# A change to a kernel

A Trainium2 kernel in raw Bass. Each change is traced through the code before it is run; then its result is given, and at the end why.

## The inputs

The reference program's inputs, by name, type and shape:

~~~text
r_dense_features: float32 [2048, 128]
ids: int32 [2048, 26]
tbl_0: float32 [1250, 128]
tbl_1: float32 [1250, 128]
tbl_2: float32 [1250, 128]
tbl_3: float32 [12500, 128]
tbl_4: float32 [12500, 128]
tbl_5: float32 [12500, 128]
tbl_6: float32 [1000, 128]
tbl_7: float32 [12500, 128]
tbl_8: float32 [125000, 128]
tbl_9: float32 [1000, 128]
tbl_10: float32 [1000, 128]
tbl_11: float32 [1250, 128]
tbl_12: float32 [1000, 128]
tbl_13: float32 [1250, 128]
tbl_14: float32 [1000, 128]
tbl_15: float32 [1000, 128]
tbl_16: float32 [1000, 128]
tbl_17: float32 [12500, 128]
tbl_18: float32 [1000, 128]
tbl_19: float32 [1250, 128]
tbl_20: float32 [1250, 128]
tbl_21: float32 [12500, 128]
tbl_22: float32 [12500, 128]
tbl_23: float32 [12500, 128]
tbl_24: float32 [1000, 128]
tbl_25: float32 [1000, 128]
W_top1: float32 [607, 512]
b_top1: float32 [512]
W_top2: float32 [512, 256]
b_top2: float32 [256]
W_top3: float32 [256, 1]
~~~

## The kernel

This version passes the check below.

~~~python
from contextlib import ExitStack
import numpy as np
import concourse.bass as bass
from concourse import mybir
P = 128
QUAD = 32
TILES = 2
CHUNK = 4
GROUP = 4
GROUPS_PER_UNIT = 16
ROWS_AT_MOST = 1024
SLOTS = 4
ON_CHIP = (14, 15, 16, 24, 25)
DMA = 16
CHUNK_VECTORS = [[0, 1, 2, 3], [4, 5, 6, 7], [8, 9, 10, 11], [17, 18, 19, 20], [21, 22, 23], [12, 13, 26]]
DOT_BLOCKS = {0: (0, 1), 1: (2, 3)}
STEPS = [("look up", 2), ("place", 2), ("layer 1", 0), ("build", 4), ("look up", 3), ("place", 3), ("layer 1", 1),
         ("look up", 4), ("place", 4), ("layer 1", 2), ("transpose 0", 0), ("transpose 0", 1), ("layer 1", 3),
         ("transpose 0", 2), ("build next", 0), ("layer 1", 4), ("transpose 0", 3), ("layer 1", 5),
         ("transpose 0", 4), ("transpose 0", 5), ("build next", 1), ("layer 1", 6), ("gram", 0),
         ("transpose 1", 0), ("transpose 1", 1), ("layer 1", 7), ("transpose 1", 2), ("transpose 1", 3),
         ("gram", 1), ("transpose 1", 4), ("transpose 1", 5), ("split", 0), ("layer 2", 0), ("layer 2", 1),
         ("gram", 2), ("look up next", 0), ("gram", 3), ("place next", 0), ("build next", 2), ("split", 1),
         ("layer 2", 2), ("layer 2", 3), ("look up next", 1), ("place next", 1), ("build next", 3), ("layer 3", 0)]
FIRST_STEPS = [("look up", 2), ("place", 2), ("build", 4), ("look up", 3), ("place", 3), ("look up", 4), ("place", 4),
               ("transpose 0", 0), ("transpose 0", 1), ("transpose 0", 2), ("transpose 0", 3), ("transpose 0", 4),
               ("transpose 0", 5), ("build next", 0), ("gram", 0), ("gram", 1), ("transpose 1", 0), ("transpose 1", 1),
               ("transpose 1", 2), ("transpose 1", 3), ("transpose 1", 4), ("transpose 1", 5), ("split", 0),
               ("build next", 1), ("gram", 2), ("look up next", 0), ("gram", 3), ("place next", 0), ("build next", 2),
               ("split", 1), ("look up next", 1), ("place next", 1), ("build next", 3)]
LAST_STEPS = [("look up", 2), ("place", 2), ("layer 1", 0), ("build", 4), ("look up", 3), ("place", 3), ("layer 1", 1),
              ("look up", 4), ("place", 4), ("layer 1", 2), ("transpose 0", 0), ("transpose 0", 1), ("layer 1", 3),
              ("transpose 0", 2), ("layer 1", 4), ("transpose 0", 3), ("layer 1", 5), ("transpose 0", 4),
              ("transpose 0", 5), ("layer 1", 6), ("gram", 0), ("layer 1", 7), ("transpose 1", 0), ("transpose 1", 1),
              ("gram", 1), ("transpose 1", 2), ("transpose 1", 3), ("layer 2", 0), ("layer 2", 1), ("transpose 1", 4),
              ("transpose 1", 5), ("split", 0), ("gram", 2), ("layer 2", 2), ("layer 2", 3), ("gram", 3),
              ("layer 3", 0), ("split", 1)]
SPLIT_WEIGHTS_AFTER = ("gram", 0)
WEIGHT_PARTS = 4
def runs_of(vectors):
    runs = []
    for n, v in enumerate(vectors):
        if runs and v == runs[-1][0] + runs[-1][1]:
            runs[-1][1] += 1
        else:
            runs.append([v, 1, n])
    return runs
def dlrm_tower(nc, table, dense, ids, ids_t, W1, b1, W2, b2, W3, out):
    fp32, fp32r, int32 = mybir.dt.float32, mybir.dt.float32r, mybir.dt.int32
    ALU, ACT = mybir.AluOpType, mybir.ActivationFunctionType
    B, F = ids.shape
    D = dense.shape[1]
    N1, N2 = W2.shape
    V = F + 1
    KT = -(-F // 4)
    last_rows = (F - 4 * (KT - 1)) * QUAD
    NS = P * TILES
    PAIRS = B // NS
    UNITS = P // (GROUP * GROUPS_PER_UNIT)
    GRAM_ROWS = P - (QUAD - V)
    C1, C2 = N1 // P, N2 // P
    first_pair_row = D + F
    last_dense_row = first_pair_row + F * (F - 1) // 2
    WEIGHT_DMAS = 6 + (F - 1) + 4
    gathers_of = [[f for f in chunk if f != F] for chunk in CHUNK_VECTORS]
    gathered = sum(gathers_of, [])
    G, X = len(gathered), len(ON_CHIP)
    TR = table[ON_CHIP[0]].shape[0]
    M = ROWS_AT_MOST // P
    TP = TR // M
    assert all(table[f].shape[0] == TR for f in ON_CHIP) and TP * M == TR
    CHUNKS = len(CHUNK_VECTORS)
    assert sorted(gathered + [*ON_CHIP]) == list(range(F))
    ahead = [("look up", n) for kind, n in STEPS if kind == "look up next"]
    fills = ahead + [step for step in STEPS if step[0] in ("look up", "transpose 0", "transpose 1")]
    FILLS = len(fills)
    assert FILLS == X + 2 * CHUNKS
    def fill_no(p, kind, n):
        at = p * FILLS + fills.index(("look up" if kind == "place" else kind, n))
        return at % 2, at // 2
    def last_fill(p, h, b):
        kinds = (f"transpose {h}", "look up")
        return max(fill_no(p, *fill)[1] for fill in fills if fill[0] in kinds and fill_no(p, *fill)[0] == b)
    with ExitStack() as ctx:
        def sb(name, shape, dt=fp32):
            return ctx.enter_context(nc.sbuf_tensor(name, shape, dt))
        def sem(name):
            return ctx.enter_context(nc.semaphore(name))
        ids_sb = sb("ids_sb", [P, SLOTS, F], int32)
        rows = sb("rows", [P, SLOTS, G, D])
        dense_rows = sb("dense_rows", [P, TILES, D])
        ids_wide = sb("ids_wide", [TP, X, NS], int32)
        row_id = sb("row_id", [TP, M], int32)
        onehot = sb("onehot", [TP, 2, M, NS], fp32r)
        table_hi = sb("table_hi", [TP, X, M, D], fp32r)
        table_lo = sb("table_lo", [TP, X, M, D], fp32r)
        vecs = sb("vecs", [D, NS, QUAD])
        dots = sb("dots", [P, KT + 1, NS])
        dots_hi = sb("dots_hi", [P, KT + 1, NS], fp32r)
        dots_lo = sb("dots_lo", [P, KT + 1, NS], fp32r)
        h1 = sb("h1", [P, C1, NS])
        h2 = sb("h2", [P, C2, NS])
        y = sb("y", [QUAD + 1, PAIRS // 2, NS])
        w1_hi = sb("w1_hi", [P, KT + 1, N1], fp32r)
        w1_lo = sb("w1_lo", [P, KT + 1, N1], fp32r)
        w2 = sb("w2", [P, C1, N2])
        w3 = sb("w3", [P, C2])
        bias1 = sb("bias1", [P, C1])
        bias2 = sb("bias2", [P, C2])
        ident = sb("ident", [P, P])
        staging = [place[0:TP].rearrange(flat)[:, s * M * D:(s + 1) * M * D]
                   for place, flat, tables in ((dots, "p k s -> p (k s)", 2), (vecs, "p s v -> p (s v)", X - 2))
                   for s in range(tables)]
        w1 = rows[:, 2:4].rearrange("p s g d -> p (s g d)")[:, 0:(KT + 2) * N1].rearrange("p (k n) -> p k n", n=N1)
        weight_parts = [slice(k, k + (KT + 1) // WEIGHT_PARTS) for k in range(0, KT + 1, (KT + 1) // WEIGHT_PARTS)]
        fill_ps = [ctx.enter_context(nc.psum_tensor(f"fill_ps{b}", [P, CHUNK, P], fp32)) for b in range(2)]
        gram_ps = ctx.enter_context(nc.psum_tensor("gram_ps", [P, GROUPS_PER_UNIT, P], fp32))
        mlp_ps = [ctx.enter_context(nc.psum_tensor(f"mlp_ps{b}", [P, 2, NS], fp32)) for b in range(2)]
        looked_up = [fill_ps[b][:].rearrange("d v s -> d (v s)")[:, 0:NS] for b in range(2)]
        ids_landed = [sem(f"ids_landed{s}") for s in range(SLOTS)]
        dense_landed = [sem(f"dense_landed{h}") for h in range(TILES)]
        rows_landed = [[sem(f"rows_landed{s}_{n}") for n in range(CHUNKS)] for s in range(SLOTS)]
        gathers_begun = sem("gathers_begun")
        ids_wide_landed = sem("ids_wide_landed")
        table_landed = [sem(f"table_landed{x}") for x in range(X)]
        table_hi_ready = sem("table_hi_ready")
        table_lo_ready = sem("table_lo_ready")
        weights_landed = sem("weights_landed")
        w1_zeroed = sem("w1_zeroed")
        w1_summed = sem("w1_summed")
        w1_hi_ready = sem("w1_hi_ready")
        w1_lo_ready = sem("w1_lo_ready")
        ident_zeroed = sem("ident_zeroed")
        ident_ready = sem("ident_ready")
        row_id_ready = sem("row_id_ready")
        pads_zeroed = sem("pads_zeroed")
        onehot_ready = sem("onehot_ready")
        filled = [sem(f"filled{b}") for b in range(2)]
        moved = [sem(f"moved{b}") for b in range(2)]
        gram_ready = sem("gram_ready")
        dots_moved = [sem(f"dots_moved{e}") for e in range(2)]
        split_hi = sem("split_hi")
        split_lo = sem("split_lo")
        dots_padded = sem("dots_padded")
        layer1_ready = sem("layer1_ready")
        h1_ready = sem("h1_ready")
        layer2_ready = sem("layer2_ready")
        h2_ready = sem("h2_ready")
        y_ps_ready = sem("y_ps_ready")
        y_moved = sem("y_moved")
        out_written = sem("out_written")
        ids_of = ids.rearrange("(q s p) f -> q s p f", s=SLOTS, p=P)
        dense_of = dense.rearrange("(i h p) d -> i h p d", h=TILES, p=P)
        def run_pairs(engine, pair):
            pair(0, 0, first=True)
            with engine.Fori(0, PAIRS // 2 - 1) as q:
                pair(q, 1)
                pair(q + 1, 0)
            pair(PAIRS // 2 - 1, 1, last=True)
        def before(q, p):
            return (q, 0) if p else (q - 1, 1)
        def after(q, p):
            return (q + 1, 0) if p else (q, 1)
        def steps(q, p, first, last):
            for kind, n in FIRST_STEPS if first else LAST_STEPS if last else STEPS:
                if kind.startswith("layer"):
                    if not first:
                        yield kind, n, *before(q, p)
                elif kind.endswith("next"):
                    if not last:
                        yield kind[:-5], n, *after(q, p)
                else:
                    yield kind, n, q, p
        def move_fill(copy, b, kind, n):
            if kind == "place":
                return copy(vecs[:, :, ON_CHIP[n]], looked_up[b])
            h = int(kind[-1])
            for f, m, at in runs_of(CHUNK_VECTORS[n]):
                last = copy(vecs[:, h * P:(h + 1) * P, f:f + m].rearrange("d s v -> d v s"), fill_ps[b][:, at:at + m, :])
                if f + m == V:
                    last = copy(dots[:, KT, h * P:(h + 1) * P], fill_ps[b][:, at + m - 1, :])
            return last
        def move_dots(copy, blocks, h, u):
            at = h * P + u * GROUP * GROUPS_PER_UNIT
            for s in blocks:
                for r in range(4):
                    n = len(range(r, F, 4))
                    last = copy(
                        dots[r * QUAD:(r + 1) * QUAD, 0:n, at + s:at + GROUP * GROUPS_PER_UNIT:GROUP]
                        .rearrange("f k g -> f g k"),
                        gram_ps[s * QUAD:(s + 1) * QUAD, :, s * F + r:(s + 1) * F:4])
            return last
        block = ctx.enter_context(nc.Block())
        @block.sync
        def _(sp):
            for s in range(SLOTS):
                sp.dma_start(ids_sb[:, s, :], ids_of[0, s]).then_inc(ids_landed[s], DMA)
                if s < TILES:
                    sp.dma_start(dense_rows[:, s, :], dense_of[0, s]).then_inc(dense_landed[s], DMA)
                if s < 2:
                    sp.dma_start(staging[s], table[ON_CHIP[s]].rearrange("(p m) d -> p (m d)", m=M)).then_inc(table_landed[s], DMA)
            sp.dma_start(ids_wide[:], ids_t[:, 0:NS].partition_broadcast(TP)).then_inc(ids_wide_landed, DMA)
            for x in range(2, X):
                sp.dma_start(staging[x], table[ON_CHIP[x]].rearrange("(p m) d -> p (m d)", m=M)).then_inc(table_landed[x], DMA)
            sp.dma_start(w1[:, KT, :], W1[0:D, :]).then_inc(weights_landed, DMA)
            sp.dma_start(w1[:, KT + 1, :], W1[last_dense_row:last_dense_row + D, :]).then_inc(weights_landed, DMA)
            sp.dma_start(w2[:], W2.rearrange("(c p) n -> p c n", p=P)).then_inc(weights_landed, DMA)
            sp.dma_start(w3[:], W3.rearrange("(c p) o -> p (c o)", p=P), allow_slow_non_contiguous=True).then_inc(weights_landed, DMA)
            sp.dma_start(bias1[:], b1.rearrange("(c p) -> p c", p=P), allow_slow_non_contiguous=True).then_inc(weights_landed, DMA)
            sp.dma_start(bias2[:], b2.rearrange("(c p) -> p c", p=P), allow_slow_non_contiguous=True).then_inc(weights_landed, DMA)
            sp.wait_ge(w1_zeroed, 1)
            row = first_pair_row
            for g in range(F - 1):
                at, n = (g % 4) * QUAD, F - 1 - g
                sp.dma_start(w1[at + g + 1:at + F, g // 4, :], W1[row:row + n, :]).then_inc(weights_landed, DMA)
                row += n
            for r in range(4):
                at, n = r * QUAD + F, len(range(r, F, 4))
                sp.dma_start(w1[at:at + 1, 0:n, :],
                              W1[D + r:D + F:4, :].rearrange("(o k) n -> o k n", o=1)).then_inc(weights_landed, DMA)
            def load_pair(i, p, q_of_slots):
                if q_of_slots is not None:
                    for s in (2 * p, 2 * p + 1):
                        b, no = fill_no(p, f"transpose {s % 2}", CHUNKS - 1)
                        sp.wait_ge(filled[b], (q_of_slots - 1) * FILLS + (no + 1))
                        sp.dma_start(ids_sb[:, s, :], ids_of[bass.ds(q_of_slots, 1), s].rearrange("o p f -> (o p) f")).then_inc(ids_landed[s], DMA)
                sp.wait_ge(onehot_ready, i * X)
                cols = ids_t[:, i * NS:(i + 1) * NS] if isinstance(i, int) else ids_t[:, bass.ds(i * NS, NS)]
                sp.dma_start(ids_wide[:], cols.partition_broadcast(TP)).then_inc(ids_wide_landed, DMA)
                for h in range(TILES):
                    (q, pp) = (0, 0) if isinstance(i, int) else before(q_of_slots, p)
                    b, no = fill_no(pp, f"transpose {h}", CHUNKS - 1)
                    sp.wait_ge(filled[b], q * FILLS + (no + 1))
                    tile = dense_of[i, h] if isinstance(i, int) else dense_of[bass.ds(i, 1), h].rearrange("o p d -> (o p) d")
                    sp.dma_start(dense_rows[:, h, :], tile).then_inc(dense_landed[h], DMA)
            load_pair(1, 1, None)
            with sp.Fori(1, PAIRS // 2) as q:
                for p in range(2):
                    load_pair(2 * q + p, p, q)
            sp.wait_ge(y_moved, PAIRS)
            out_of = out.rearrange("(q p s) o -> p (o q) s", p=2, s=NS)
            for p in range(2):
                sp.dma_start(out_of[p:p + 1], y[p * QUAD:p * QUAD + 1]).then_inc(out_written, DMA)
            sp.wait_ge(out_written, 2 * DMA)
        @block.gpsimd
        def _(pool):
            nc.gpsimd.memset(ident[:], 0.0).then_inc(ident_zeroed, 1)
            pool.wait_ge(ident_zeroed, 1)
            nc.gpsimd.affine_select(out=ident[:], in_=ident[:], compare_op=ALU.not_equal, fill=1.0,
                                    base=0, pattern=[[-1, P]], channel_multiplier=1).then_inc(ident_ready, 1)
            nc.gpsimd.iota(row_id[:], pattern=[[1, M]], base=0, channel_multiplier=M).then_inc(row_id_ready, 1)
            def gather(s):
                for n in range(CHUNKS):
                    for f in gathers_of[n]:
                        nc.gpsimd.indirect_dma_start(
                            out=rows[:, s, gathered.index(f), :], out_offset=None, in_=table[f],
                            in_offset=bass.IndirectOffsetOnAxis(ap=ids_sb[:, s, f:f + 1], axis=0),
                        ).then_inc(rows_landed[s][n], DMA)
            for s in range(SLOTS):
                if s == 2:
                    pool.wait_ge(w1_lo_ready, WEIGHT_PARTS)
                pool.wait_ge(ids_landed[s], DMA)
                gather(s)
            with pool.Fori(1, PAIRS // 2) as q:
                for s in range(SLOTS):
                    pool.wait_ge(ids_landed[s], (q + 1) * DMA)
                    b, no = fill_no(s // 2, f"transpose {s % 2}", CHUNKS - 1)
                    pool.wait_ge(filled[b], (q - 1) * FILLS + (no + 1))
                    pool.sem_inc(gathers_begun, 1)
                    gather(s)
        @block.scalar
        def _(act):
            def copy(out_ap, in_ap):
                return nc.scalar.activation(out_ap, in_ap, ACT.Copy)
            def relu1(q, p, b):
                act.wait_ge(layer1_ready, (2 * q + p) * 2 + (b + 1))
                for c in (2 * b, 2 * b + 1):
                    last = nc.scalar.activation(h1[:, c, :], mlp_ps[b][:, c % 2, :], ACT.Relu, bias=bias1[:, c:c + 1])
                last.then_inc(h1_ready, 1)
            def relu2(q, p, m):
                act.wait_ge(layer2_ready, (2 * q + p) * C2 + (m + 1))
                nc.scalar.activation(h2[:, m, :], mlp_ps[m][:, 0, :], ACT.Relu, bias=bias2[:, m:m + 1]).then_inc(h2_ready, 1)
            def split(q, p, h):
                for e in range(2):
                    act.wait_ge(dots_moved[e], (2 * q + p) * (TILES * UNITS) + ((h + 1) * UNITS))
                tile = slice(h * P, (h + 1) * P)
                copy(dots_hi[:, :, tile], dots[:, :, tile]).then_inc(split_hi, 1)
            def place(q, p, kind, n):
                b, no = fill_no(p, kind, n)
                if b == 1:
                    act.wait_ge(filled[1], q * FILLS + (no + 1))
                    move_fill(copy, 1, kind, n).then_inc(moved[1], 1)
            def pair(i, h, first=False, last=False):
                for kind, n, q, p in steps(i, h, first, last):
                    if kind.startswith("transpose") or kind == "place":
                        place(q, p, kind, n)
                    elif kind == "gram":
                        act.wait_ge(gram_ready, (2 * q + p) * (TILES * UNITS) + (n + 1))
                        move_dots(copy, DOT_BLOCKS[1], n // UNITS, n % UNITS).then_inc(dots_moved[1], 1)
                    elif kind == "split":
                        split(q, p, n)
                    elif kind == "layer 1" and n % 4 == 3:
                        relu1(q, p, n // 4)
                    elif kind == "layer 2" and n % 2:
                        relu2(q, p, n // 2)
                    if first and (kind, n) == SPLIT_WEIGHTS_AFTER:
                        act.wait_ge(w1_summed, 1)
                        for part in weight_parts:
                            copy(w1_hi[:, part], w1[:, part]).then_inc(w1_hi_ready, 1)
            for x in range(X):
                act.wait_ge(table_landed[x], DMA)
                copy(table_hi[:, x].rearrange("p m d -> p (m d)"), staging[x]).then_inc(table_hi_ready, 1)
            act.wait_ge(table_lo_ready, X)
            for _, n in ahead:
                place(0, 0, "place", n)
            run_pairs(act, pair)
            for b in range(2):
                relu1(PAIRS // 2 - 1, 1, b)
            for m in range(C2):
                relu2(PAIRS // 2 - 1, 1, m)
        @block.vector
        def _(dve):
            def build_onehot(q, p, x):
                if x >= 2:
                    b, no = fill_no(p, "look up", x - 2)
                    dve.wait_ge(filled[b], q * FILLS + (no + 1))
                nc.vector.tensor_tensor(
                    onehot[:, x % 2], ids_wide[:, x, :].unsqueeze(1).to_broadcast([TP, M, NS]),
                    row_id[:].unsqueeze(2).to_broadcast([TP, M, NS]), ALU.is_equal).then_inc(onehot_ready, 1)
            def move_y(q, p):
                dve.wait_ge(y_ps_ready, 2 * q + (p + 1))
                to = y[p * QUAD:p * QUAD + 1, q, :] if isinstance(q, int) else \
                    y[p * QUAD:p * QUAD + 1, bass.ds(q, 1), :].rearrange("o q s -> o (q s)")
                nc.vector.tensor_scalar(to, mlp_ps[1][0:1, 1, :], 1.0, None, ALU.mult).then_inc(y_moved, 1)
            def split(q, p, h):
                dve.wait_ge(split_hi, (2 * q + p) * TILES + (h + 1))
                tile = slice(h * P, (h + 1) * P)
                nc.vector.tensor_tensor(dots_lo[:, :, tile], dots[:, :, tile], dots_hi[:, :, tile].bitcast(fp32),
                                        ALU.subtract).then_inc(split_lo, 1)
            def place(q, p, kind, n):
                b, no = fill_no(p, kind, n)
                if b == 0:
                    dve.wait_ge(filled[0], q * FILLS + (no + 1))
                    move_fill(nc.vector.tensor_copy, 0, kind, n).then_inc(moved[0], 1)
            def pair(i, h, first=False, last=False):
                for kind, n, q, p in steps(i, h, first, last):
                    if kind.startswith("transpose") or kind == "place":
                        place(q, p, kind, n)
                    elif kind == "gram":
                        dve.wait_ge(gram_ready, (2 * q + p) * (TILES * UNITS) + (n + 1))
                        move_dots(nc.vector.tensor_copy, DOT_BLOCKS[0], n // UNITS, n % UNITS).then_inc(dots_moved[0], 1)
                    elif kind == "split":
                        split(q, p, n)
                    elif kind == "layer 3":
                        move_y(q, p)
                    elif kind == "build":
                        if n == 0:
                            dve.wait_ge(ids_wide_landed, (2 * q + (p + 1)) * DMA)
                        build_onehot(q, p, n)
                    if first and (kind, n) == SPLIT_WEIGHTS_AFTER:
                        dve.wait_ge(weights_landed, WEIGHT_DMAS * DMA)
                        nc.vector.tensor_tensor(w1[:, KT, :], w1[:, KT, :], w1[:, KT + 1, :], ALU.add).then_inc(w1_summed, 1)
                        for at, part in enumerate(weight_parts):
                            dve.wait_ge(w1_hi_ready, at + 1)
                            nc.vector.tensor_tensor(w1_lo[:, part], w1[:, part], w1_hi[:, part].bitcast(fp32),
                                                    ALU.subtract).then_inc(w1_lo_ready, 1)
            nc.vector.memset(gram_ps[P - QUAD:P], 0.0)
            nc.vector.memset(w1[:, 0:KT, :], 0.0).then_inc(w1_zeroed, 1)
            for x in range(X):
                dve.wait_ge(table_hi_ready, x + 1)
                nc.vector.tensor_tensor(table_lo[:, x].rearrange("p m d -> p (m d)"), staging[x],
                                        table_hi[:, x].rearrange("p m d -> p (m d)").bitcast(fp32),
                                        ALU.subtract).then_inc(table_lo_ready, 1)
                if x in (1, 2):
                    if x == 1:
                        dve.wait_ge(row_id_ready, 1)
                        dve.wait_ge(ids_wide_landed, DMA)
                    build_onehot(0, 0, x - 1)
            dve.wait_ge(table_lo_ready, X)
            nc.vector.memset(dots[last_rows:P, KT - 1, :], 0.0).then_inc(dots_padded, 1)
            nc.vector.memset(vecs[:, :, V:QUAD], 0.0).then_inc(pads_zeroed, 1)
            for _, n in ahead:
                place(0, 0, "place", n)
            for x in range(2, 4):
                build_onehot(0, 0, x)
            run_pairs(dve, pair)
            move_y(PAIRS // 2 - 1, 1)
        @block.tensor
        def _(pe):
            def wait_bank(q, p, b, no):
                if not (isinstance(q, int) and q == 0 and no == 0):
                    pe.wait_ge(moved[b], q * FILLS + no)
            def look_up(q, p, x, first):
                b, no = fill_no(p, "look up", x)
                if first:
                    pe.wait_ge(table_lo_ready, x + 1)
                pe.wait_ge(onehot_ready, (2 * q + p) * X + (x + 1))
                wait_bank(q, p, b, no)
                for m in range(M):
                    for part in (table_hi, table_lo):
                        last = nc.tensor.matmul(looked_up[b], part[:, x, m, :], onehot[:, x % 2, m, :],
                                                start=(m == 0 and part is table_hi), stop=(m == M - 1 and part is table_lo))
                last.then_inc(filled[b], 1)
            def transpose(q, p, h, n):
                b, no = fill_no(p, f"transpose {h}", n)
                s = 2 * p + h
                pe.wait_ge(rows_landed[s][n], (q + 1) * (len(gathers_of[n]) * DMA))
                if F in CHUNK_VECTORS[n]:
                    pe.wait_ge(dense_landed[h], (2 * q + (p + 1)) * DMA)
                wait_bank(q, p, b, no)
                for at, v in enumerate(CHUNK_VECTORS[n]):
                    source = dense_rows[:, h, :] if v == F else rows[:, s, gathered.index(v), :]
                    last = nc.tensor.transpose(fill_ps[b][:, at, :], source, ident[:])
                last.then_inc(filled[b], 1)
            def gram(q, p, n, first):
                h, u = n // UNITS, n % UNITS
                if first and n == 0:
                    pe.wait_ge(pads_zeroed, 1)
                    pe.wait_ge(dots_padded, 1)
                if u == 0:
                    for b in range(2):
                        pe.wait_ge(moved[b], q * FILLS + (last_fill(p, h, b) + 1))
                if not (first and n == 0):
                    for e in range(2):
                        pe.wait_ge(dots_moved[e], (2 * q + p) * (TILES * UNITS) + n)
                for g in range(GROUPS_PER_UNIT):
                    at = h * P + (u * GROUPS_PER_UNIT + g) * GROUP
                    last = nc.tensor.matmul(gram_ps[0:GRAM_ROWS, g, 0:GROUP * F].rearrange("p (s g) -> p s g", s=GROUP),
                                            vecs[:, at:at + GROUP, :].rearrange("d s v -> d (s v)")[:, 0:GRAM_ROWS],
                                            vecs[:, at:at + GROUP, 0:F], start=True, stop=True)
                last.then_inc(gram_ready, 1)
            products = [(w, dots_hi, k) for w in (w1_hi, w1_lo) for k in range(KT + 1)] + [(w1_hi, dots_lo, k) for k in range(KT + 1)]
            def layer1(q, p, n):
                if n == 0:
                    pe.wait_ge(split_hi, (2 * q + (p + 1)) * TILES)
                if n == 1:
                    pe.wait_ge(split_lo, (2 * q + (p + 1)) * TILES)
                c, half = n // 2, len(products) // 2
                for w, d, k in products[half:] if n % 2 else products[:half]:
                    last = nc.tensor.matmul(mlp_ps[c // 2][:, c % 2, :], w[:, k, c * P:(c + 1) * P], d[:, k, :],
                                            start=((w, d, k) == products[0]), stop=((w, d, k) == products[-1]))
                if n % 4 == 3:
                    last.then_inc(layer1_ready, 1)
            def layer2(q, p, n):
                if n < 2:
                    pe.wait_ge(h1_ready, (2 * q + p) * 2 + (n + 1))
                m = n // 2
                for c in range(n % 2 * C1 // 2, (n % 2 + 1) * C1 // 2):
                    last = nc.tensor.matmul(mlp_ps[m][:, 0, :], w2[:, c, m * P:(m + 1) * P], h1[:, c, :],
                                            start=(c == 0), stop=(c == C1 - 1))
                if n % 2:
                    last.then_inc(layer2_ready, 1)
            def layer3(q, p):
                pe.wait_ge(h2_ready, (2 * q + p) * C2 + C2)
                for m in range(C2):
                    last = nc.tensor.matmul(mlp_ps[1][0:1, 1, :], w3[:, m:m + 1], h2[:, m, :],
                                            start=(m == 0), stop=(m == C2 - 1))
                last.then_inc(y_ps_ready, 1)
            def pair(i, h, first=False, last=False):
                for kind, n, q, p in steps(i, h, first, last):
                    if kind == "look up":
                        look_up(q, p, n, first)
                    elif kind in ("transpose 0", "transpose 1"):
                        transpose(q, p, int(kind[-1]), n)
                    elif kind == "gram":
                        gram(q, p, n, first)
                    elif kind == "layer 1":
                        layer1(q, p, n)
                    elif kind == "layer 2":
                        layer2(q, p, n)
                    elif kind == "layer 3":
                        layer3(q, p)
            pe.wait_ge(ident_ready, 1)
            for _, n in ahead:
                look_up(0, 0, n, True)
            run_pairs(pe, pair)
            pe.wait_ge(y_moved, PAIRS - 1)
            for n in range(2 * C1):
                layer1(PAIRS // 2 - 1, 1, n)
            for n in range(2 * C2):
                layer2(PAIRS // 2 - 1, 1, n)
            layer3(PAIRS // 2 - 1, 1)
def kernel(**inputs):
    import concourse.bacc as bacc
    from concourse.bass_utils import run_bass_kernel_spmd
    nc = bacc.Bacc("TRN2", target_bir_lowering=False, num_devices=1)
    inputs["ids_t"] = np.asarray(inputs["ids"]).T[list(ON_CHIP)]
    arrays, aps = {}, {}
    for name, a in inputs.items():
        a = np.ascontiguousarray(a)
        arrays[f"in_{name}"] = a
        aps[name] = nc.dram_tensor(f"in_{name}", a.shape, mybir.dt.from_np(a.dtype), kind="ExternalInput").ap()
    B, F = inputs["ids"].shape
    out = nc.dram_tensor("out_y", (B, 1), mybir.dt.float32, kind="ExternalOutput").ap()
    dlrm_tower(nc, [aps[f"tbl_{f}"] for f in range(F)], aps["r_dense_features"], aps["ids"], aps["ids_t"],
               aps["W_top1"], aps["b_top1"], aps["W_top2"], aps["b_top2"], aps["W_top3"], out)
    return run_bass_kernel_spmd(nc, [arrays], core_ids=[0]).results[0]["out_y"]
~~~

## The check

Each version is built for the chip and then run in the instruction-level simulator with its race detector on. The run must end, and the outputs must be finite and agree with the reference within bounds. A version can fail by a data race, a semaphore race, a deadlock, NaN or inf, wrong values, a read of memory that it has not written, or a refusal by the build. The simulator fills memory that was never written with NaN and refuses most reads of bytes that still belong to an earlier tile.

## Change 1, to the kernel above

~~~diff
--- before.py
+++ after.py
@@ -13,30 +13,28 @@
 ON_CHIP = (14, 15, 16, 24, 25)
 DMA = 16
 CHUNK_VECTORS = [[0, 1, 2, 3], [4, 5, 6, 7], [8, 9, 10, 11], [17, 18, 19, 20], [21, 22, 23], [12, 13, 26]]
-DOT_BLOCKS = {0: (0, 1), 1: (2, 3)}
-STEPS = [("look up", 2), ("place", 2), ("layer 1", 0), ("build", 4), ("look up", 3), ("place", 3), ("layer 1", 1),
-         ("look up", 4), ("place", 4), ("layer 1", 2), ("transpose 0", 0), ("transpose 0", 1), ("layer 1", 3),
-         ("transpose 0", 2), ("build next", 0), ("layer 1", 4), ("transpose 0", 3), ("layer 1", 5),
-         ("transpose 0", 4), ("transpose 0", 5), ("build next", 1), ("layer 1", 6), ("gram", 0),
-         ("transpose 1", 0), ("transpose 1", 1), ("layer 1", 7), ("transpose 1", 2), ("transpose 1", 3),
-         ("gram", 1), ("transpose 1", 4), ("transpose 1", 5), ("split", 0), ("layer 2", 0), ("layer 2", 1),
-         ("gram", 2), ("look up next", 0), ("gram", 3), ("place next", 0), ("build next", 2), ("split", 1),
-         ("layer 2", 2), ("layer 2", 3), ("look up next", 1), ("place next", 1), ("build next", 3), ("layer 3", 0)]
+STEPS = [("look up", 2), ("place", 2), ("look up", 3), ("place", 3), ("layer 1", 0), ("layer 1", 1), ("build", 4),
+         ("layer 1", 2), ("look up", 4), ("place", 4), ("transpose 0", 0), ("transpose 0", 1), ("layer 1", 3),
+         ("transpose 0", 2), ("transpose 0", 3), ("layer 1", 4), ("transpose 0", 4), ("transpose 0", 5),
+         ("layer 1", 5), ("build next", 0), ("gram", 0), ("transpose 1", 0), ("transpose 1", 1), ("layer 1", 6),
+         ("layer 1", 7), ("transpose 1", 2), ("transpose 1", 3), ("build next", 1), ("gram", 1),
+         ("transpose 1", 4), ("transpose 1", 5), ("split", 0), ("layer 2", 0), ("layer 2", 1), ("layer 2", 2),
+         ("gram", 2), ("look up next", 0), ("look up next", 1), ("build next", 2), ("build next", 3),
+         ("place next", 0), ("place next", 1), ("gram", 3), ("layer 2", 3), ("split", 1), ("layer 3", 0)]
 FIRST_STEPS = [("look up", 2), ("place", 2), ("build", 4), ("look up", 3), ("place", 3), ("look up", 4), ("place", 4),
                ("transpose 0", 0), ("transpose 0", 1), ("transpose 0", 2), ("transpose 0", 3), ("transpose 0", 4),
                ("transpose 0", 5), ("build next", 0), ("gram", 0), ("gram", 1), ("transpose 1", 0), ("transpose 1", 1),
-               ("transpose 1", 2), ("transpose 1", 3), ("transpose 1", 4), ("transpose 1", 5), ("split", 0),
-               ("build next", 1), ("gram", 2), ("look up next", 0), ("gram", 3), ("place next", 0), ("build next", 2),
-               ("split", 1), ("look up next", 1), ("place next", 1), ("build next", 3)]
-LAST_STEPS = [("look up", 2), ("place", 2), ("layer 1", 0), ("build", 4), ("look up", 3), ("place", 3), ("layer 1", 1),
-              ("look up", 4), ("place", 4), ("layer 1", 2), ("transpose 0", 0), ("transpose 0", 1), ("layer 1", 3),
-              ("transpose 0", 2), ("layer 1", 4), ("transpose 0", 3), ("layer 1", 5), ("transpose 0", 4),
-              ("transpose 0", 5), ("layer 1", 6), ("gram", 0), ("layer 1", 7), ("transpose 1", 0), ("transpose 1", 1),
-              ("gram", 1), ("transpose 1", 2), ("transpose 1", 3), ("layer 2", 0), ("layer 2", 1), ("transpose 1", 4),
-              ("transpose 1", 5), ("split", 0), ("gram", 2), ("layer 2", 2), ("layer 2", 3), ("gram", 3),
-              ("layer 3", 0), ("split", 1)]
+               ("transpose 1", 2), ("transpose 1", 3), ("build next", 1), ("transpose 1", 4), ("transpose 1", 5),
+               ("split", 0), ("gram", 2), ("look up next", 0), ("look up next", 1), ("build next", 2), ("build next", 3),
+               ("place next", 0), ("place next", 1), ("gram", 3), ("split", 1)]
+LAST_STEPS = [("look up", 2), ("place", 2), ("look up", 3), ("place", 3), ("layer 1", 0), ("layer 1", 1), ("build", 4),
+              ("layer 1", 2), ("look up", 4), ("place", 4), ("transpose 0", 0), ("transpose 0", 1), ("layer 1", 3),
+              ("transpose 0", 2), ("transpose 0", 3), ("layer 1", 4), ("transpose 0", 4), ("transpose 0", 5),
+              ("layer 1", 5), ("gram", 0), ("transpose 1", 0), ("transpose 1", 1), ("layer 1", 6), ("layer 1", 7),
+              ("transpose 1", 2), ("transpose 1", 3), ("gram", 1), ("transpose 1", 4), ("transpose 1", 5), ("split", 0),
+              ("layer 2", 0), ("layer 2", 1), ("gram", 2), ("layer 2", 2), ("layer 2", 3), ("gram", 3), ("layer 3", 0),
+              ("split", 1)]
 SPLIT_WEIGHTS_AFTER = ("gram", 0)
-WEIGHT_PARTS = 4
 def runs_of(vectors):
     runs = []
     for n, v in enumerate(vectors):
@@ -45,23 +43,23 @@
         else:
             runs.append([v, 1, n])
     return runs
-def dlrm_tower(nc, table, dense, ids, ids_t, W1, b1, W2, b2, W3, out):
+def dlrm_tower(nc, table, dense, ids, ids_t, w1_rows, partner_rows, b1, W2, b2, W3, out):
     fp32, fp32r, int32 = mybir.dt.float32, mybir.dt.float32r, mybir.dt.int32
     ALU, ACT = mybir.AluOpType, mybir.ActivationFunctionType
     B, F = ids.shape
     D = dense.shape[1]
     N1, N2 = W2.shape
     V = F + 1
-    KT = -(-F // 4)
-    last_rows = (F - 4 * (KT - 1)) * QUAD
+    HALF = V // 2
+    COLUMNS, PARTNERS = HALF + 1, V - HALF - 1
+    KT = -(-COLUMNS // 4)
+    last_rows = (COLUMNS - 4 * (KT - 1)) * QUAD
     NS = P * TILES
     PAIRS = B // NS
     UNITS = P // (GROUP * GROUPS_PER_UNIT)
     GRAM_ROWS = P - (QUAD - V)
     C1, C2 = N1 // P, N2 // P
-    first_pair_row = D + F
-    last_dense_row = first_pair_row + F * (F - 1) // 2
-    WEIGHT_DMAS = 6 + (F - 1) + 4
+    WEIGHT_DMAS = 5
     gathers_of = [[f for f in chunk if f != F] for chunk in CHUNK_VECTORS]
     gathered = sum(gathers_of, [])
     G, X = len(gathered), len(ON_CHIP)
@@ -72,6 +70,7 @@
     CHUNKS = len(CHUNK_VECTORS)
     assert sorted(gathered + [*ON_CHIP]) == list(range(F))
     ahead = [("look up", n) for kind, n in STEPS if kind == "look up next"]
+    placed_ahead = [("place", n) for _, n in ahead]
     fills = ahead + [step for step in STEPS if step[0] in ("look up", "transpose 0", "transpose 1")]
     FILLS = len(fills)
     assert FILLS == X + 2 * CHUNKS
@@ -108,11 +107,9 @@
         bias1 = sb("bias1", [P, C1])
         bias2 = sb("bias2", [P, C2])
         ident = sb("ident", [P, P])
-        staging = [place[0:TP].rearrange(flat)[:, s * M * D:(s + 1) * M * D]
-                   for place, flat, tables in ((dots, "p k s -> p (k s)", 2), (vecs, "p s v -> p (s v)", X - 2))
-                   for s in range(tables)]
+        staging = [vecs[0:TP].rearrange("p s v -> p (s v)")[:, x * M * D:(x + 1) * M * D] for x in range(X)]
+        partner = sb("partner", [P, 4, KT], int32)
         w1 = rows[:, 2:4].rearrange("p s g d -> p (s g d)")[:, 0:(KT + 2) * N1].rearrange("p (k n) -> p k n", n=N1)
-        weight_parts = [slice(k, k + (KT + 1) // WEIGHT_PARTS) for k in range(0, KT + 1, (KT + 1) // WEIGHT_PARTS)]
         fill_ps = [ctx.enter_context(nc.psum_tensor(f"fill_ps{b}", [P, CHUNK, P], fp32)) for b in range(2)]
         gram_ps = ctx.enter_context(nc.psum_tensor("gram_ps", [P, GROUPS_PER_UNIT, P], fp32))
         mlp_ps = [ctx.enter_context(nc.psum_tensor(f"mlp_ps{b}", [P, 2, NS], fp32)) for b in range(2)]
@@ -126,7 +123,7 @@
         table_hi_ready = sem("table_hi_ready")
         table_lo_ready = sem("table_lo_ready")
         weights_landed = sem("weights_landed")
-        w1_zeroed = sem("w1_zeroed")
+        partner_landed = sem("partner_landed")
         w1_summed = sem("w1_summed")
         w1_hi_ready = sem("w1_hi_ready")
         w1_lo_ready = sem("w1_lo_ready")
@@ -138,7 +135,9 @@
         filled = [sem(f"filled{b}") for b in range(2)]
         moved = [sem(f"moved{b}") for b in range(2)]
         gram_ready = sem("gram_ready")
-        dots_moved = [sem(f"dots_moved{e}") for e in range(2)]
+        columns_moved = sem("columns_moved")
+        partners_begun = sem("partners_begun")
+        dots_moved = sem("dots_moved")
         split_hi = sem("split_hi")
         split_lo = sem("split_lo")
         dots_padded = sem("dots_padded")
@@ -161,6 +160,8 @@
             return (q, 0) if p else (q - 1, 1)
         def after(q, p):
             return (q + 1, 0) if p else (q, 1)
+        def is_first(q, p):
+            return isinstance(q, int) and (q, p) == (0, 0)
         def steps(q, p, first, last):
             for kind, n in FIRST_STEPS if first else LAST_STEPS if last else STEPS:
                 if kind.startswith("layer"):
@@ -180,16 +181,13 @@
                 if f + m == V:
                     last = copy(dots[:, KT, h * P:(h + 1) * P], fill_ps[b][:, at + m - 1, :])
             return last
-        def move_dots(copy, blocks, h, u):
-            at = h * P + u * GROUP * GROUPS_PER_UNIT
-            for s in blocks:
-                for r in range(4):
-                    n = len(range(r, F, 4))
-                    last = copy(
-                        dots[r * QUAD:(r + 1) * QUAD, 0:n, at + s:at + GROUP * GROUPS_PER_UNIT:GROUP]
-                        .rearrange("f k g -> f g k"),
-                        gram_ps[s * QUAD:(s + 1) * QUAD, :, s * F + r:(s + 1) * F:4])
-            return last
+        def dots_of_block(n, block, columns, shift):
+            at = n * GROUP * GROUPS_PER_UNIT + block
+            for r in range(4):
+                m = len(range(r, columns, 4))
+                yield (r, dots[r * QUAD:(r + 1) * QUAD, 0:m, at:at + GROUP * (GROUPS_PER_UNIT - 1) + 1:GROUP]
+                       .rearrange("f k g -> f g k"),
+                       gram_ps[block * QUAD:(block + 1) * QUAD, :, block * V + shift + r:block * V + shift + columns:4])
         block = ctx.enter_context(nc.Block())
         @block.sync
         def _(sp):
@@ -202,22 +200,12 @@
             sp.dma_start(ids_wide[:], ids_t[:, 0:NS].partition_broadcast(TP)).then_inc(ids_wide_landed, DMA)
             for x in range(2, X):
                 sp.dma_start(staging[x], table[ON_CHIP[x]].rearrange("(p m) d -> p (m d)", m=M)).then_inc(table_landed[x], DMA)
-            sp.dma_start(w1[:, KT, :], W1[0:D, :]).then_inc(weights_landed, DMA)
-            sp.dma_start(w1[:, KT + 1, :], W1[last_dense_row:last_dense_row + D, :]).then_inc(weights_landed, DMA)
+            sp.dma_start(partner[:], partner_rows).then_inc(partner_landed, DMA)
+            sp.dma_start(w1, w1_rows).then_inc(weights_landed, DMA)
             sp.dma_start(w2[:], W2.rearrange("(c p) n -> p c n", p=P)).then_inc(weights_landed, DMA)
             sp.dma_start(w3[:], W3.rearrange("(c p) o -> p (c o)", p=P), allow_slow_non_contiguous=True).then_inc(weights_landed, DMA)
             sp.dma_start(bias1[:], b1.rearrange("(c p) -> p c", p=P), allow_slow_non_contiguous=True).then_inc(weights_landed, DMA)
             sp.dma_start(bias2[:], b2.rearrange("(c p) -> p c", p=P), allow_slow_non_contiguous=True).then_inc(weights_landed, DMA)
-            sp.wait_ge(w1_zeroed, 1)
-            row = first_pair_row
-            for g in range(F - 1):
-                at, n = (g % 4) * QUAD, F - 1 - g
-                sp.dma_start(w1[at + g + 1:at + F, g // 4, :], W1[row:row + n, :]).then_inc(weights_landed, DMA)
-                row += n
-            for r in range(4):
-                at, n = r * QUAD + F, len(range(r, F, 4))
-                sp.dma_start(w1[at:at + 1, 0:n, :],
-                              W1[D + r:D + F:4, :].rearrange("(o k) n -> o k n", o=1)).then_inc(weights_landed, DMA)
             def load_pair(i, p, q_of_slots):
                 if q_of_slots is not None:
                     for s in (2 * p, 2 * p + 1):
@@ -258,7 +246,7 @@
                         ).then_inc(rows_landed[s][n], DMA)
             for s in range(SLOTS):
                 if s == 2:
-                    pool.wait_ge(w1_lo_ready, WEIGHT_PARTS)
+                    pool.wait_ge(w1_lo_ready, KT + 1)
                 pool.wait_ge(ids_landed[s], DMA)
                 gather(s)
             with pool.Fori(1, PAIRS // 2) as q:
@@ -281,14 +269,15 @@
                 act.wait_ge(layer2_ready, (2 * q + p) * C2 + (m + 1))
                 nc.scalar.activation(h2[:, m, :], mlp_ps[m][:, 0, :], ACT.Relu, bias=bias2[:, m:m + 1]).then_inc(h2_ready, 1)
             def split(q, p, h):
-                for e in range(2):
-                    act.wait_ge(dots_moved[e], (2 * q + p) * (TILES * UNITS) + ((h + 1) * UNITS))
+                act.wait_ge(dots_moved, (2 * q + p) * (TILES * UNITS) + ((h + 1) * UNITS))
                 tile = slice(h * P, (h + 1) * P)
                 copy(dots_hi[:, :, tile], dots[:, :, tile]).then_inc(split_hi, 1)
             def place(q, p, kind, n):
                 b, no = fill_no(p, kind, n)
                 if b == 1:
                     act.wait_ge(filled[1], q * FILLS + (no + 1))
+                    if (kind, n) in placed_ahead and not is_first(q, p):
+                        act.wait_ge(gram_ready, (2 * q + p) * (TILES * UNITS))
                     move_fill(copy, 1, kind, n).then_inc(moved[1], 1)
             def pair(i, h, first=False, last=False):
                 for kind, n, q, p in steps(i, h, first, last):
@@ -296,7 +285,10 @@
                         place(q, p, kind, n)
                     elif kind == "gram":
                         act.wait_ge(gram_ready, (2 * q + p) * (TILES * UNITS) + (n + 1))
-                        move_dots(copy, DOT_BLOCKS[1], n // UNITS, n % UNITS).then_inc(dots_moved[1], 1)
+                        for block in range(GROUP):
+                            for r, to, products in dots_of_block(n, block, COLUMNS, 0):
+                                last_copy = copy(to, products)
+                            last_copy.then_inc(columns_moved, 1)
                     elif kind == "split":
                         split(q, p, n)
                     elif kind == "layer 1" and n % 4 == 3:
@@ -305,7 +297,7 @@
                         relu2(q, p, n // 2)
                     if first and (kind, n) == SPLIT_WEIGHTS_AFTER:
                         act.wait_ge(w1_summed, 1)
-                        for part in weight_parts:
+                        for part in range(KT + 1):
                             copy(w1_hi[:, part], w1[:, part]).then_inc(w1_hi_ready, 1)
             for x in range(X):
                 act.wait_ge(table_landed[x], DMA)
@@ -341,14 +333,22 @@
                 b, no = fill_no(p, kind, n)
                 if b == 0:
                     dve.wait_ge(filled[0], q * FILLS + (no + 1))
+                    if (kind, n) in placed_ahead and not is_first(q, p):
+                        dve.wait_ge(gram_ready, (2 * q + p) * (TILES * UNITS))
                     move_fill(nc.vector.tensor_copy, 0, kind, n).then_inc(moved[0], 1)
             def pair(i, h, first=False, last=False):
                 for kind, n, q, p in steps(i, h, first, last):
                     if kind.startswith("transpose") or kind == "place":
                         place(q, p, kind, n)
                     elif kind == "gram":
-                        dve.wait_ge(gram_ready, (2 * q + p) * (TILES * UNITS) + (n + 1))
-                        move_dots(nc.vector.tensor_copy, DOT_BLOCKS[0], n // UNITS, n % UNITS).then_inc(dots_moved[0], 1)
+                        for block in range(GROUP):
+                            dve.wait_ge(columns_moved, (2 * q + p) * (TILES * UNITS * GROUP) + (n * GROUP + block + 1))
+                            dve.sem_inc(partners_begun, 1)
+                            for r, to, products in dots_of_block(n, block, PARTNERS, COLUMNS):
+                                rows_of = partner[block * QUAD:(block + 1) * QUAD, r, 0:to.shape[2]]
+                                last_copy = nc.vector.copy_predicated(
+                                    to, rows_of.unsqueeze(1).to_broadcast([QUAD, GROUPS_PER_UNIT, to.shape[2]]), products)
+                        last_copy.then_inc(dots_moved, 1)
                     elif kind == "split":
                         split(q, p, n)
                     elif kind == "layer 3":
@@ -360,12 +360,11 @@
                     if first and (kind, n) == SPLIT_WEIGHTS_AFTER:
                         dve.wait_ge(weights_landed, WEIGHT_DMAS * DMA)
                         nc.vector.tensor_tensor(w1[:, KT, :], w1[:, KT, :], w1[:, KT + 1, :], ALU.add).then_inc(w1_summed, 1)
-                        for at, part in enumerate(weight_parts):
+                        for at, part in enumerate(range(KT + 1)):
                             dve.wait_ge(w1_hi_ready, at + 1)
                             nc.vector.tensor_tensor(w1_lo[:, part], w1[:, part], w1_hi[:, part].bitcast(fp32),
                                                     ALU.subtract).then_inc(w1_lo_ready, 1)
             nc.vector.memset(gram_ps[P - QUAD:P], 0.0)
-            nc.vector.memset(w1[:, 0:KT, :], 0.0).then_inc(w1_zeroed, 1)
             for x in range(X):
                 dve.wait_ge(table_hi_ready, x + 1)
                 nc.vector.tensor_tensor(table_lo[:, x].rearrange("p m d -> p (m d)"), staging[x],
@@ -383,6 +382,7 @@
                 place(0, 0, "place", n)
             for x in range(2, 4):
                 build_onehot(0, 0, x)
+            dve.wait_ge(partner_landed, DMA)
             run_pairs(dve, pair)
             move_y(PAIRS // 2 - 1, 1)
         @block.tensor
@@ -421,13 +421,12 @@
                     for b in range(2):
                         pe.wait_ge(moved[b], q * FILLS + (last_fill(p, h, b) + 1))
                 if not (first and n == 0):
-                    for e in range(2):
-                        pe.wait_ge(dots_moved[e], (2 * q + p) * (TILES * UNITS) + n)
+                    pe.wait_ge(dots_moved, (2 * q + p) * (TILES * UNITS) + n)
                 for g in range(GROUPS_PER_UNIT):
                     at = h * P + (u * GROUPS_PER_UNIT + g) * GROUP
-                    last = nc.tensor.matmul(gram_ps[0:GRAM_ROWS, g, 0:GROUP * F].rearrange("p (s g) -> p s g", s=GROUP),
+                    last = nc.tensor.matmul(gram_ps[0:GRAM_ROWS, g, 0:GROUP * V].rearrange("p (s g) -> p s g", s=GROUP),
                                             vecs[:, at:at + GROUP, :].rearrange("d s v -> d (s v)")[:, 0:GRAM_ROWS],
-                                            vecs[:, at:at + GROUP, 0:F], start=True, stop=True)
+                                            vecs[:, at:at + GROUP, 0:V], start=True, stop=True)
                 last.then_inc(gram_ready, 1)
             products = [(w, dots_hi, k) for w in (w1_hi, w1_lo) for k in range(KT + 1)] + [(w1_hi, dots_lo, k) for k in range(KT + 1)]
             def layer1(q, p, n):
@@ -485,13 +484,30 @@
     from concourse.bass_utils import run_bass_kernel_spmd
     nc = bacc.Bacc("TRN2", target_bir_lowering=False, num_devices=1)
     inputs["ids_t"] = np.asarray(inputs["ids"]).T[list(ON_CHIP)]
+    W1 = np.asarray(inputs.pop("W_top1"))
+    B, F = inputs["ids"].shape
+    D = inputs["r_dense_features"].shape[1]
+    half, columns = (F + 1) // 2, (F + 1) // 2 + 1
+    k_tiles = -(-columns // 4)
+    w1_rows = np.zeros((P, k_tiles + 2, W1.shape[1]), W1.dtype)
+    partner_rows = np.zeros((P, 4, k_tiles), np.int32)
+    for m in range(columns):
+        for f in range(F + 1):
+            second = m < f <= m + half and m + columns <= F
+            a, b = sorted((f, m + columns if second else m))
+            partner_rows[f::QUAD, m % 4, m // 4] = second
+            if a != b and (second or (m - f) % (F + 1) <= half):
+                row = D + a if b == F else D + F + a * (F - 1) - a * (a - 1) // 2 + b - a - 1
+                w1_rows[m % 4 * QUAD + f, m // 4] = W1[row]
+    w1_rows[:, k_tiles] = W1[:D]
+    w1_rows[:, k_tiles + 1] = W1[-D:]
+    inputs["w1_rows"], inputs["partner_rows"] = w1_rows, partner_rows
     arrays, aps = {}, {}
     for name, a in inputs.items():
         a = np.ascontiguousarray(a)
         arrays[f"in_{name}"] = a
         aps[name] = nc.dram_tensor(f"in_{name}", a.shape, mybir.dt.from_np(a.dtype), kind="ExternalInput").ap()
-    B, F = inputs["ids"].shape
     out = nc.dram_tensor("out_y", (B, 1), mybir.dt.float32, kind="ExternalOutput").ap()
     dlrm_tower(nc, [aps[f"tbl_{f}"] for f in range(F)], aps["r_dense_features"], aps["ids"], aps["ids_t"],
-               aps["W_top1"], aps["b_top1"], aps["W_top2"], aps["b_top2"], aps["W_top3"], out)
+               aps["w1_rows"], aps["partner_rows"], aps["b_top1"], aps["W_top2"], aps["b_top2"], aps["W_top3"], out)
     return run_bass_kernel_spmd(nc, [arrays], core_ids=[0]).results[0]["out_y"]
~~~

### Trace

1. The hunks, in order.
 - STEPS, FIRST_STEPS and LAST_STEPS are reordered: the two look-aheads run together, `place next` moves before `("gram", 3)`, and `("layer 2", 2)` moves before `("gram", 2)`.
 - `WEIGHT_PARTS` goes. `COLUMNS`, `PARTNERS`, `KT` and `last_rows` are recomputed, and `WEIGHT_DMAS = 5`.
 - `staging` sits wholly in `vecs`. `partner` [128, 4, KT] int32 is new.
 - Semaphores: `w1_zeroed` goes, `partner_landed`, `columns_moved` and `partners_begun` come, and `dots_moved` becomes one.
 - `move_dots` becomes `dots_of_block`. SP loads one `w1_rows`, and the zero memset is gone.
 - ACT copies columns. DVE runs `copy_predicated` over them. `place` gains a `gram_ready` wait.
 - The gram product is V wide. The host builds `w1_rows` and `partner_rows`.

2. Sizes. F=26 and V=27, so HALF=13, COLUMNS=14, PARTNERS=13, KT=4 and `last_rows`=(14-12)*32=64. D=128, N1=512 and N2=256 follow from the tile shapes and the bank use. The gram output is 4*27=108 of 128 columns per g, and four g fill one 2 KiB bank, so no matmul crosses a bank. `rhs` `vecs[:, at:at+4, 0:27]` matches. Column 26 is written by the last chunk (`[12, 13, 26]`). The `dots` buffers shrink and `partner` adds 64 bytes per partition, so space is no concern.

3. Is every `dots` element written? Columns m=r+4k under 14 give 4,4,3,3 entries for r=0..3. Rows 64 to 127 of k=3 come from `memset(dots[last_rows:P, KT - 1, :], 0.0)`, and k=4 is the dense copy. Rows f=27..31 come from zeroed vector pads, and gram rows 123..127 from the initial memset. For n=3, block 3, the slice starts at 195 and ends at 255. Everything is covered.

4. Does the fold count each pair once? A position keeps column m where the weight needs (m-f)%27 in 1..13. `second` holds for f-m in 1..13, where (m-f)%27 is 14..26, so the two sets are disjoint. Second entries hold m'=m+14 (14..26) with f=m'-13..m'-1. So each vector m of the 27 owns its 13 cyclic predecessors, which is every unordered pair once. The host's row D+F+a*25-a(a-1)/2+b-a-1 equals the old running `row`, and D+a is the old dense-pair row. The diagonal has weight zero. Values agree.

5. Is `copy_predicated` legal? Output is SBUF at quadrant r, mask SBUF at quadrant `block`, data PSUM at quadrant `block`. The Trainium skill's VectorE page has the compiler refuse CopyPredicated when its SBUF inputs start on different partitions; here only the mask is an SBUF input, with the PSUM data on the same quadrant. At most one input is PSUM, as the PSUM page demands. Shapes are all [32, 16, n], n = 4,3,3,3. The skill does not say which mask dtypes it takes; int32 is an integer mask as wide as the data.

6. The ACT to DVE order on `dots`. ACT writes four r copies for a block and increments `columns_moved`. DVE waits `(2q+p)*16 + n*4+block+1`: first 1, for pair 1 n=2 block 3 it is 16+12=28, matching four increments per gram. `partners_begun` is never waited on. DVE then overwrites. `dots_moved` rises by one per gram.
 ACT's `split` waits (2q+p)*4+(h+1)*2, which also covers ACT's own copies, since DVE waited on them. DVE's subtraction waits `split_hi`. The removed second `dots_moved` wait is thus carried transitively.

7. PSUM conflicts: ACT may be at block 3 while DVE is at block 0, in the same banks. Partitions 96-127 against 0-31 are different quadrants, and the PSUM page says different quadrants of one bank run clean. Could ACT reach the next gram's block 0 while DVE is on block 0? ACT waits `gram_ready` n+1, and PE waits `dots_moved` for n, after DVE's last block. Closed.

8. `place next` before gram 3: can it hang? For next pair i it waits `gram_ready` 4*i, which needs the current gram 3. PE's gram 3 (u=1) waits only `dots_moved` n=3, from DVE's gram 2, already past. PE before it runs look-ups 0 and 1, needing `build next` 0 and 1 (earlier on DVE) and banks freed by the transposes. `build next` 2 and 3 wait on those look-ups. No cycle. The wait also keeps the placement from overwriting `vecs` under gram 3. `is_first` exempts only the prologue.

9. One-hot slots: `build next` 0 has no wait on look-up 4's read of slot 0. It follows `transpose 0` 5 on DVE; whichever parity, a transpose moved by DVE was filled after look-up 4 on PE, which completes in program order. Slot 1 likewise follows look-up 3. The `build 4` step waits on `filled` of look-up 2.

10. MLP banks. Layer 1 n=4 overwrites `mlp_ps[1]` after `move_y` of the pair before? In p=0, look-up 4 waits `moved[0]` for look-up 2's place, after `move_y` on DVE; in p=1, `transpose 0` 0 waits for look-up 3's place. Both precede it. `("layer 2", 2)` writes bank 1 after n=1 waited for both relu1.
 `dots_hi` is rewritten by split 0 only after gram 1, which follows layer 1 n=7. The dense row of `dots` is rewritten after layer 1 n=1 waited `split_lo`.

11. Layer 1 has 15 products, halves of 7 and 8. The first half reads `w1_lo` k=0,1 with only a `split_hi` wait. In pair 0 DVE wrote `w1_lo` before gram 1's `dots_moved`, which PE's gram 2 awaited. Closed there. Start and stop still fall on the first and last product.

12. Weights: five DMAs on `weights_landed` meet 80. `w1_rows` [128, 6, 512] fills w1 (3072 of 5376 words), so no memset is needed. `w1_lo_ready` reaches 5, what `KT + 1` in the gather awaits. `partner_landed` is awaited by DVE before `run_pairs`. Staging takes 5*1024 of 8192 words of `vecs`; both placers and the pad memset follow `table_lo_ready` X.

13. LAST_STEPS: layer 3 needs relu2 1, which ACT does before gram 3; PE issues gram 3 before layer 3. It drains.

14. No fault was found. The riskiest access is DVE's predicated write over ACT's columns, closed by `dve.wait_ge(columns_moved, ...)`; the remaining doubt is the builder's view of that instruction. The forecast is a pass.

Verdict before the run: it passes the check (chance of passing: 85 in 100).

### Result

The version passed the check.

## Why change 1 passed

A near version failed with a data race:

~~~text
RaceCondition: Single-core race (core 0)
READ(partner) without proper synchronization with prior op WRITE(partner) that updates weights_landed to 16, but this READ only waited on weights_landed >= 0. The prior op is SDMA packets on HWDGE queue of SP (qSPDynamicHW) engines 0,1,2,3,4,5,6,7,8,9,10,11,12,13,14,15 (#12 on engine 0).
Prior Instruction I-64 :  SP DMACopy out=[dt.int32@partner_set:[[16, 128], [1, 16]]] in=[dt.int32@in_partner_rows_set:[[16, 128], [1, 16]]] queue=qSPDynamicHW mode=Copy oob_is_err=True cce_op=AluOpType.bypass single_packet=False ant_dge_precooked=True  update:S[weights_landed]+=16
[cut]
~~~

From that version to this one (the hunks that bear on the fault; 5 others are left out):

~~~diff
--- before.py
+++ after.py
@@ -60,5 +60,5 @@
     GRAM_ROWS = P - (QUAD - V)
     C1, C2 = N1 // P, N2 // P
-    WEIGHT_DMAS = 6
+    WEIGHT_DMAS = 5
     gathers_of = [[f for f in chunk if f != F] for chunk in CHUNK_VECTORS]
     gathered = sum(gathers_of, [])
@@ -123,4 +124,5 @@
         table_lo_ready = sem("table_lo_ready")
         weights_landed = sem("weights_landed")
+        partner_landed = sem("partner_landed")
         w1_summed = sem("w1_summed")
         w1_hi_ready = sem("w1_hi_ready")
@@ -197,5 +201,5 @@
             for x in range(2, X):
                 sp.dma_start(staging[x], table[ON_CHIP[x]].rearrange("(p m) d -> p (m d)", m=M)).then_inc(table_landed[x], DMA)
-            sp.dma_start(partner[:], partner_rows).then_inc(weights_landed, DMA)
+            sp.dma_start(partner[:], partner_rows).then_inc(partner_landed, DMA)
             sp.dma_start(w1, w1_rows).then_inc(weights_landed, DMA)
             sp.dma_start(w2[:], W2.rearrange("(c p) n -> p c n", p=P)).then_inc(weights_landed, DMA)
@@ -375,4 +383,5 @@
             for x in range(2, 4):
                 build_onehot(0, 0, x)
+            dve.wait_ge(partner_landed, DMA)
             run_pairs(dve, pair)
             move_y(PAIRS // 2 - 1, 1)
~~~

The easiest place to break was DVE's first read of `partner`. In the first pair, `copy_predicated` reads it inside `("gram", 0)`. DVE waits on the weights with `dve.wait_ge(weights_landed, WEIGHT_DMAS * DMA)`, but only under `SPLIT_WEIGHTS_AFTER`, which the loop body reaches after that gram's code.

The near version loaded `partner` with `.then_inc(weights_landed, DMA)` and `WEIGHT_DMAS = 6`. Its message says so: READ(partner) "only waited on weights_landed >= 0" against the DMA that updates `weights_landed` to 16. The wait for 96 came too late for gram 0.

This version gives the load its own semaphore, `.then_inc(partner_landed, DMA)`, and DVE runs `dve.wait_ge(partner_landed, DMA)` before `run_pairs`. The weights wait is now 5*16 = 80. One DMA on `partner_landed` makes the full 16 unambiguous. The deciding rule is in the Trainium skill's DMA page and the message: a DMA's data counts as landed once its full increment has been waited on, a partial count does not show it, and in the near version DVE had waited for none of it before its read of `partner`.

The other new risk, DVE overwriting ACT's columns, is held by `dve.wait_ge(columns_moved, ...)`. The earlier `place next` is held by the `gram_ready` wait in `place`; no run shown here tests that wait by itself.

The trace in hindsight. The forecast was right. Step 12 decided it against the near version's fault: `partner_landed` is awaited by DVE before `run_pairs`. Steps 6 to 8 closed the other new hazards. The trace ranked the predicated write over ACT's columns as riskiest, while the near run broke on the mask's landing, which step 12 covered in one clause. The doubt left in steps 5 and 14, whether the builder takes an int32 mask for `copy_predicated` with PSUM data, rested on no printed rule; the pass settles it for this build and simulator, not for a chip.

To carry over. When a change adds a loaded constant, find its first read in the unrolled first trip and check that before it the same engine waits for that DMA's full count, or for an increment that another engine makes after such a wait; a shared wait that stands later in the step order does not cover it.
